# A change to a kernel

A Trainium2 kernel in raw Bass. Each change is traced through the code before it is run; then its result is given, and at the end why.

## The reference

~~~python
import numpy as np
import jax
import jax.numpy as jnp
def _softmax(x, axis=-1):
    return jax.nn.softmax(x, axis=axis)
def _gelu(x):
    return jax.nn.gelu(x, approximate=True)
def _silu(x):
    return jax.nn.silu(x)
def _sigmoid(x):
    return jax.nn.sigmoid(x)
def _layernorm(x, axis=-1, eps=1e-05):
    m = jnp.mean(x, axis=axis, keepdims=True)
    v = jnp.var(x, axis=axis, keepdims=True)
    return (x - m) / jnp.sqrt(v + eps)
def _scatter_add(tgt, idx, src, axis=0):
    return tgt.at[idx].add(src)
def _segment_sum(src, seg, n):
    return jax.ops.segment_sum(src, seg, n)
kernel_name = 'mk_rec_standalone_d1_rec_r8_48ca29'
def setup_inputs(seed: int=0):
    np.random.seed(seed)
    _w = jnp.asarray
    def _rec_inputs():
        import jax
        import jax.numpy as jnp
        _rk = jax.random.key(seed)
        r_inputs = 0.000470451 + 0.999764 * jax.random.normal(jax.random.fold_in(_rk, 1), (2048, 32, 64), jnp.float32)
        return r_inputs
    r_inputs = _rec_inputs()
    def _L0_rec_setup():
        import jax, jax.numpy as jnp
        import numpy as np
        NUM_FIELDS = 32
        EMB_DIM = 64
        BATCH = 1024
        key = jax.random.key(seed)
        inputs = jax.random.normal(key, (BATCH, NUM_FIELDS, EMB_DIM), dtype=jnp.float32)
        return {'inputs': inputs}
    _L0_rec_all = _L0_rec_setup()
    _L0_rec_in = {k: v for k, v in _L0_rec_all.items() if k in ()}
    del _L0_rec_all
    return {'r_inputs': r_inputs}
def reference(r_inputs):
    import jax
    import jax.numpy as jnp
    def _L0_rec_ref(inputs):
        import jax, jax.numpy as jnp
        import numpy as np
        NUM_FIELDS = 32
        EMB_DIM = 64
        BATCH = 1024
        F, D = (NUM_FIELDS, EMB_DIM)
        x = inputs.reshape(-1, F, D)
        B = x.shape[0]
        xt = jnp.transpose(x, (0, 2, 1))
        had = jnp.einsum('bhd,bmd->bhmd', xt, xt)
        had = had.reshape(B, F, D, D)
        iu, ju = jnp.triu_indices(D, k=1)
        V = had[:, :, iu, ju]
        return V.reshape(B, -1)
    y = _L0_rec_ref(r_inputs)
    return y
_drawn_inputs = setup_inputs
def setup_inputs(seed=0):
    import zlib
    import numpy as np
    out = dict(_drawn_inputs(seed))
    spreads = {}
    factors = {}
    for name, (base, spread) in spreads.items():
        noise = np.random.default_rng([zlib.crc32(name.encode()), seed]).standard_normal(out[name].shape)
        drawn = base * np.exp(spread * noise) if base else spread * noise
        out[name] = jnp.asarray(drawn.astype(out[name].dtype))
    for name, factor in factors.items():
        out[name] = (out[name] * factor).astype(out[name].dtype)
    return out
~~~

## The kernel

This version passes the check below.

~~~python
from contextlib import ExitStack
import concourse.bass as bass
from concourse import mybir
F32 = mybir.dt.float32
MULT = mybir.AluOpType.mult
P = 128
SLOTS = 2
BUFFERS = 2
HALVES = 2
GROUP = 8
PAD = 8
FIRST_GROUPS = (2, 2, 4, 8, 8, 8)
def row_order(D):
    upper = [(0, 1)] + [(i, 2) for i in range(1, D - 1, 2)] + [(D - 1, 1)]
    lower = [(i, 2) for i in range(D, 2 * D - 2, 2)] + [(2 * D - 2, 1)]
    order = []
    for n in range(max(len(upper), len(lower))):
        order += upper[n:n + 1] + lower[n:n + 1]
    return order
def build(nc: bass.Bass, x_dram: bass.AP, out_dram: bass.AP):
    batch, D, H = x_dram.shape
    F = H // 2
    ROWS = H - 1
    row_starts = [i * (H - 1) - i * (i - 1) // 2 for i in range(ROWS + 1)]
    PAIRS = row_starts[-1]
    TILES = batch // P
    W = 3 * D
    assert F == D and out_dram.shape[1] == F * PAIRS
    first_plan, f = [], 0
    for k in FIRST_GROUPS:
        first_plan.append((f, f + k))
        f += k
    plan = [(f, f + GROUP) for f in range(0, F, GROUP)]
    assert first_plan[-1][1] == F
    UNITS, FIRST_UNITS = len(plan), len(first_plan)
    order = row_order(D)
    assert sum(m for _, m in order) == ROWS
    STEPS = len(order)
    def first_unit(t):
        return 0 if t == 0 else FIRST_UNITS + (t - 1) * UNITS
    x_tiles = x_dram.rearrange("(t p) d h -> t p (d h)", p=P)
    out_tiles = out_dram.rearrange("(t p) n -> t p n", p=P)
    COPIES = 2 * HALVES
    with ExitStack() as ctx:
        x_rows = [ctx.enter_context(nc.sbuf_tensor(f"x_row{s}", [P, D * H], F32)) for s in range(SLOTS)]
        expanded = [ctx.enter_context(nc.sbuf_tensor(f"expanded{s}", [P, F * W + PAD], F32))
                    for s in range(SLOTS)]
        products = [ctx.enter_context(nc.sbuf_tensor(f"products{b}", [P, GROUP * PAIRS], F32))
                    for b in range(BUFFERS)]
        pads_set = ctx.enter_context(nc.semaphore("pads_set"))
        x_loaded = [ctx.enter_context(nc.semaphore(f"x_loaded{s}")) for s in range(SLOTS)]
        tile_expanded = ctx.enter_context(nc.semaphore("tile_expanded"))
        rows_computed = ctx.enter_context(nc.semaphore("rows_computed"))
        unit_stored = [ctx.enter_context(nc.semaphore(f"unit_stored{b}")) for b in range(BUFFERS)]
        block = ctx.enter_context(nc.Block())
        @block.gpsimd
        def _(pool):
            for s in range(SLOTS):
                nc.gpsimd.memset(expanded[s][:, F * W:F * W + PAD], 0.0).then_inc(pads_set, 1)
        @block.scalar
        def _(act):
            def load(t, slot):
                act.dma_start(x_rows[slot][:, :], x_tiles[t]).then_inc(x_loaded[slot], 16)
            def expand(slot):
                by_field = x_rows[slot][:, :].rearrange("p (d f two) -> p f two d", d=D, two=2)
                wide = expanded[slot][:, 0:F * W].rearrange("p (f w) -> p f w", w=W)
                for half in range(HALVES):
                    f0, f1 = half * F // HALVES, (half + 1) * F // HALVES
                    even, odd = by_field[:, f0:f1, 0, :], by_field[:, f0:f1, 1, :]
                    twice = wide[:, f0:f1, 0:2 * D].rearrange("p f (c d) -> p f c d", c=2)
                    nc.scalar.copy(twice, even.unsqueeze(2).broadcast_to([P, f1 - f0, 2, D])
                                   ).then_inc(tile_expanded, 1)
                    nc.scalar.copy(wide[:, f0:f1, 2 * D:3 * D], odd).then_inc(tile_expanded, 1)
            for t in range(SLOTS):
                load(t, t)
            for t in range(TILES):
                slot = t % SLOTS
                act.wait_ge(x_loaded[slot], 16 * (t // SLOTS + 1))
                if t >= SLOTS:
                    act.wait_ge(rows_computed, STEPS * first_unit(t - SLOTS + 1))
                expand(slot)
                if t + SLOTS < TILES:
                    act.wait_ge(tile_expanded, COPIES * (t + 1))
                    load(t + SLOTS, slot)
        @block.vector
        def _(dve):
            def multiply(slot, fields, buffer, i, m):
                f0, f1 = fields
                k, n = f1 - f0, ROWS - i
                odd = D if i >= D else 0
                pitch = products[buffer].shape[1]
                place = bass.AP(products[buffer], row_starts[i], [[pitch, P], [PAIRS, k], [n, m], [1, n]])
                pitch = expanded[slot].shape[1]
                first = bass.AP(expanded[slot], f0 * W + odd + i + 1, [[pitch, P], [W, k], [1, m], [1, n]])
                second = bass.AP(expanded[slot], (i % D) * W + D + i + 1,
                                 [[pitch, P], [0, k], [W + 1, m], [1, n]])
                return nc.vector.tensor_tensor(place, first, second, MULT)
            dve.wait_ge(pads_set, SLOTS)
            done = 0
            for t in range(TILES):
                for n, fields in enumerate(first_plan if t == 0 else plan):
                    c = first_unit(t) + n
                    if n == 0:
                        dve.wait_ge(tile_expanded, COPIES * (t + 1))
                    if c >= BUFFERS:
                        dve.wait_ge(unit_stored[c % BUFFERS], 16 * (c // BUFFERS))
                    for i, m in order:
                        if done > 1:
                            dve.wait_ge(rows_computed, done - 1)
                        multiply(t % SLOTS, fields, c % BUFFERS, i, m).then_inc(rows_computed, 1)
                        done += 1
        @block.sync
        def _(sp):
            def store(t, fields, buffer):
                f0, f1 = fields
                sp.dma_start(out_tiles[t][:, f0 * PAIRS:f1 * PAIRS],
                             products[buffer][:, 0:(f1 - f0) * PAIRS]).then_inc(unit_stored[buffer], 16)
            for t in range(TILES):
                for n, fields in enumerate(first_plan if t == 0 else plan):
                    c = first_unit(t) + n
                    sp.wait_ge(rows_computed, STEPS * (c + 1))
                    store(t, fields, c % BUFFERS)
            total = first_unit(TILES)
            for b in range(BUFFERS):
                sp.wait_ge(unit_stored[b], 16 * (total // BUFFERS))
def kernel(r_inputs):
    import numpy as np
    import concourse.bacc as bacc
    from concourse.bass_utils import run_bass_kernel_spmd
    x = np.ascontiguousarray(r_inputs)
    batch, fields, dim = x.shape
    nc = bacc.Bacc("TRN2", target_bir_lowering=False, num_devices=1)
    x_dram = nc.dram_tensor("x_dram", x.shape, mybir.dt.from_np(x.dtype), kind="ExternalInput").ap()
    out_dram = nc.dram_tensor("out_dram", (batch, fields * dim * (dim - 1) // 2), F32,
                              kind="ExternalOutput").ap()
    build(nc, x_dram, out_dram)
    result = run_bass_kernel_spmd(nc, [{"x_dram": x}], core_ids=[0])
    return result.results[0]["out_dram"]
~~~

## The check

Each version is built for the chip and then run in the instruction-level simulator with its race detector on. The run must end, and the outputs must be finite and agree with the reference within bounds. A version can fail by a data race, a semaphore race, a deadlock, NaN or inf, wrong values, a read of memory that it has not written, or a refusal by the build. The simulator fills memory that was never written with NaN and refuses most reads of bytes that still belong to an earlier tile.

## Change 1, to the kernel above

~~~diff
--- before.py
+++ after.py
@@ -6,17 +6,22 @@
 P = 128
 SLOTS = 2
 BUFFERS = 2
-HALVES = 2
 GROUP = 8
-PAD = 8
+PAD = 32
 FIRST_GROUPS = (2, 2, 4, 8, 8, 8)
-def row_order(D):
-    upper = [(0, 1)] + [(i, 2) for i in range(1, D - 1, 2)] + [(D - 1, 1)]
-    lower = [(i, 2) for i in range(D, 2 * D - 2, 2)] + [(2 * D - 2, 1)]
-    order = []
-    for n in range(max(len(upper), len(lower))):
-        order += upper[n:n + 1] + lower[n:n + 1]
-    return order
+def interleaved(*runs):
+    chains = []
+    for r0, r1 in runs:
+        chain = [(r0, 1)] if (r1 - r0) % 2 == 0 else []
+        chain += [(i, 2) for i in range(r0 + len(chain), r1 - 1, 2)] + [(r1 - 1, 1)]
+        chains.append(chain)
+    steps, last = [], {}
+    for n in range(max(len(chain) for chain in chains)):
+        for which, chain in enumerate(chains):
+            if n < len(chain):
+                steps.append((*chain[n], last.get(which)))
+                last[which] = len(steps) - 1
+    return steps
 def build(nc: bass.Bass, x_dram: bass.AP, out_dram: bass.AP):
     batch, D, H = x_dram.shape
     F = H // 2
@@ -24,7 +29,7 @@
     row_starts = [i * (H - 1) - i * (i - 1) // 2 for i in range(ROWS + 1)]
     PAIRS = row_starts[-1]
     TILES = batch // P
-    W = 3 * D
+    W = H - 1
     assert F == D and out_dram.shape[1] == F * PAIRS
     first_plan, f = [], 0
     for k in FIRST_GROUPS:
@@ -33,51 +38,56 @@
     plan = [(f, f + GROUP) for f in range(0, F, GROUP)]
     assert first_plan[-1][1] == F
     UNITS, FIRST_UNITS = len(plan), len(first_plan)
-    order = row_order(D)
-    assert sum(m for _, m in order) == ROWS
-    STEPS = len(order)
+    upper = interleaved((0, D // 2 + 1), (D // 2 + 1, D))
+    lower = interleaved((D, D + D // 2 + 1), (D + D // 2 + 1, ROWS))
     def first_unit(t):
         return 0 if t == 0 else FIRST_UNITS + (t - 1) * UNITS
     x_tiles = x_dram.rearrange("(t p) d h -> t p (d h)", p=P)
     out_tiles = out_dram.rearrange("(t p) n -> t p n", p=P)
-    COPIES = 2 * HALVES
+    COPIES = 3
     with ExitStack() as ctx:
         x_rows = [ctx.enter_context(nc.sbuf_tensor(f"x_row{s}", [P, D * H], F32)) for s in range(SLOTS)]
-        expanded = [ctx.enter_context(nc.sbuf_tensor(f"expanded{s}", [P, F * W + PAD], F32))
+        even_odd = [ctx.enter_context(nc.sbuf_tensor(f"even_odd{s}", [P, F * H + PAD], F32))
                     for s in range(SLOTS)]
+        even_twice = ctx.enter_context(nc.psum_tensor("even_twice", [P, SLOTS, F * W + PAD], F32))
         products = [ctx.enter_context(nc.sbuf_tensor(f"products{b}", [P, GROUP * PAIRS], F32))
                     for b in range(BUFFERS)]
-        pads_set = ctx.enter_context(nc.semaphore("pads_set"))
+        sbuf_pads_set = ctx.enter_context(nc.semaphore("sbuf_pads_set"))
+        psum_pads_set = ctx.enter_context(nc.semaphore("psum_pads_set"))
         x_loaded = [ctx.enter_context(nc.semaphore(f"x_loaded{s}")) for s in range(SLOTS)]
         tile_expanded = ctx.enter_context(nc.semaphore("tile_expanded"))
-        rows_computed = ctx.enter_context(nc.semaphore("rows_computed"))
+        upper_computed = ctx.enter_context(nc.semaphore("upper_computed"))
+        lower_computed = ctx.enter_context(nc.semaphore("lower_computed"))
         unit_stored = [ctx.enter_context(nc.semaphore(f"unit_stored{b}")) for b in range(BUFFERS)]
         block = ctx.enter_context(nc.Block())
-        @block.gpsimd
-        def _(pool):
-            for s in range(SLOTS):
-                nc.gpsimd.memset(expanded[s][:, F * W:F * W + PAD], 0.0).then_inc(pads_set, 1)
+        def place(buffer, k, i, m):
+            pitch = products[buffer].shape[1]
+            return bass.AP(products[buffer], row_starts[i], [[pitch, P], [PAIRS, k], [ROWS - i, m], [1, ROWS - i]])
+        def row_operand(slot, k, i, m):
+            pitch = even_odd[slot].shape[1]
+            return bass.AP(even_odd[slot], (i % D) * H + i + 1,
+                           [[pitch, P], [0, k], [H + 1, m], [1, ROWS - i]])
         @block.scalar
         def _(act):
             def load(t, slot):
                 act.dma_start(x_rows[slot][:, :], x_tiles[t]).then_inc(x_loaded[slot], 16)
             def expand(slot):
                 by_field = x_rows[slot][:, :].rearrange("p (d f two) -> p f two d", d=D, two=2)
-                wide = expanded[slot][:, 0:F * W].rearrange("p (f w) -> p f w", w=W)
-                for half in range(HALVES):
-                    f0, f1 = half * F // HALVES, (half + 1) * F // HALVES
-                    even, odd = by_field[:, f0:f1, 0, :], by_field[:, f0:f1, 1, :]
-                    twice = wide[:, f0:f1, 0:2 * D].rearrange("p f (c d) -> p f c d", c=2)
-                    nc.scalar.copy(twice, even.unsqueeze(2).broadcast_to([P, f1 - f0, 2, D])
-                                   ).then_inc(tile_expanded, 1)
-                    nc.scalar.copy(wide[:, f0:f1, 2 * D:3 * D], odd).then_inc(tile_expanded, 1)
+                even = by_field[:, :, 0, :]
+                both = even_odd[slot][:, 0:F * H].rearrange("p (f two d) -> p f two d", two=2, d=D)
+                twice = even_twice[:, slot, 0:F * W].rearrange("p (f w) -> p f w", w=W)
+                nc.scalar.copy(both, by_field).then_inc(tile_expanded, 1)
+                nc.scalar.copy(twice[:, :, 0:D - 1], even[:, :, 1:D]).then_inc(tile_expanded, 1)
+                nc.scalar.copy(twice[:, :, D - 1:W], even).then_inc(tile_expanded, 1)
             for t in range(SLOTS):
                 load(t, t)
+            act.wait_ge(psum_pads_set, SLOTS)
             for t in range(TILES):
                 slot = t % SLOTS
                 act.wait_ge(x_loaded[slot], 16 * (t // SLOTS + 1))
                 if t >= SLOTS:
-                    act.wait_ge(rows_computed, STEPS * first_unit(t - SLOTS + 1))
+                    act.wait_ge(upper_computed, len(upper) * first_unit(t - SLOTS + 1))
+                    act.wait_ge(lower_computed, len(lower) * first_unit(t - SLOTS + 1))
                 expand(slot)
                 if t + SLOTS < TILES:
                     act.wait_ge(tile_expanded, COPIES * (t + 1))
@@ -85,18 +95,14 @@
         @block.vector
         def _(dve):
             def multiply(slot, fields, buffer, i, m):
-                f0, f1 = fields
-                k, n = f1 - f0, ROWS - i
-                odd = D if i >= D else 0
-                pitch = products[buffer].shape[1]
-                place = bass.AP(products[buffer], row_starts[i], [[pitch, P], [PAIRS, k], [n, m], [1, n]])
-                pitch = expanded[slot].shape[1]
-                first = bass.AP(expanded[slot], f0 * W + odd + i + 1, [[pitch, P], [W, k], [1, m], [1, n]])
-                second = bass.AP(expanded[slot], (i % D) * W + D + i + 1,
-                                 [[pitch, P], [0, k], [W + 1, m], [1, n]])
-                return nc.vector.tensor_tensor(place, first, second, MULT)
-            dve.wait_ge(pads_set, SLOTS)
-            done = 0
+                k = fields[1] - fields[0]
+                first = bass.AP(even_twice, slot * (F * W + PAD) + fields[0] * W + i,
+                                [[SLOTS * (F * W + PAD), P], [W, k], [1, m], [1, ROWS - i]])
+                return nc.vector.tensor_tensor(place(buffer, k, i, m), first, row_operand(slot, k, i, m), MULT)
+            for s in range(SLOTS):
+                nc.vector.memset(even_twice[:, s, F * W:F * W + PAD], 0.0).then_inc(psum_pads_set, 1)
+            dve.wait_ge(psum_pads_set, SLOTS)
+            dve.wait_ge(sbuf_pads_set, SLOTS)
             for t in range(TILES):
                 for n, fields in enumerate(first_plan if t == 0 else plan):
                     c = first_unit(t) + n
@@ -104,11 +110,34 @@
                         dve.wait_ge(tile_expanded, COPIES * (t + 1))
                     if c >= BUFFERS:
                         dve.wait_ge(unit_stored[c % BUFFERS], 16 * (c // BUFFERS))
-                    for i, m in order:
-                        if done > 1:
-                            dve.wait_ge(rows_computed, done - 1)
-                        multiply(t % SLOTS, fields, c % BUFFERS, i, m).then_inc(rows_computed, 1)
-                        done += 1
+                    for i, m, follows in upper:
+                        if follows is not None:
+                            dve.wait_ge(upper_computed, len(upper) * c + follows + 1)
+                        multiply(t % SLOTS, fields, c % BUFFERS, i, m).then_inc(upper_computed, 1)
+        @block.gpsimd
+        def _(pool):
+            def multiply(slot, fields, buffer, i, m):
+                k, r = fields[1] - fields[0], i - D
+                pitch = even_odd[slot].shape[1]
+                first = bass.AP(even_odd[slot], fields[0] * H + D + r + 1,
+                                [[pitch, P], [H, k], [1, m], [1, ROWS - i]])
+                second = bass.AP(even_odd[slot], r * H + D + r + 1,
+                                 [[pitch, P], [0, k], [H + 1, m], [1, ROWS - i]])
+                return nc.gpsimd.tensor_tensor(place(buffer, k, i, m), first, second, MULT)
+            for s in range(SLOTS):
+                nc.gpsimd.memset(even_odd[s][:, F * H:F * H + PAD], 0.0).then_inc(sbuf_pads_set, 1)
+            pool.wait_ge(sbuf_pads_set, SLOTS)
+            for t in range(TILES):
+                for n, fields in enumerate(first_plan if t == 0 else plan):
+                    c = first_unit(t) + n
+                    if n == 0:
+                        pool.wait_ge(tile_expanded, COPIES * t + 1)
+                    if c >= BUFFERS:
+                        pool.wait_ge(unit_stored[c % BUFFERS], 16 * (c // BUFFERS))
+                    for i, m, follows in lower:
+                        if follows is not None:
+                            pool.wait_ge(lower_computed, len(lower) * c + follows + 1)
+                        multiply(t % SLOTS, fields, c % BUFFERS, i, m).then_inc(lower_computed, 1)
         @block.sync
         def _(sp):
             def store(t, fields, buffer):
@@ -118,7 +147,8 @@
             for t in range(TILES):
                 for n, fields in enumerate(first_plan if t == 0 else plan):
                     c = first_unit(t) + n
-                    sp.wait_ge(rows_computed, STEPS * (c + 1))
+                    sp.wait_ge(upper_computed, len(upper) * (c + 1))
+                    sp.wait_ge(lower_computed, len(lower) * (c + 1))
                     store(t, fields, c % BUFFERS)
             total = first_unit(TILES)
             for b in range(BUFFERS):
~~~

### Trace

1. The diff, hunk by hunk.
 - `HALVES` goes, `PAD` becomes 32, and `interleaved` replaces `row_order`, returning (row, count, follows).
 - `W = H - 1`. `order`/`STEPS` become the lists `upper` and `lower`, and `COPIES = 3`.
 - `expanded` is replaced by `even_odd` (SBUF, two tensors) and `even_twice` (PSUM, one tensor, two slots).
 - Semaphores: `pads_set` splits into `sbuf_pads_set` and `psum_pads_set`, and `rows_computed` into `upper_computed` and `lower_computed`.
 - Shared `place` and VectorE's `row_operand` are added. ScalarE makes three copies and has new waits.
 - VectorE clears the PSUM pads and multiplies upper rows. GpSimd clears the SBUF pads and multiplies lower rows.
 - Sync waits for both counts before a store.

2. Shapes. x is (2048, 32, 64), so D=32, H=64, F=32, ROWS=63, PAIRS=2016, TILES=16, W=63. Units number 6+15*4=66. All uses of `HALVES`, `order`, `STEPS`, `pads_set` and `rows_computed` are replaced in the diff.

3. Row coverage. Run (0,17) has odd length: (0,2)..(14,2),(16,1), 9 steps. Run (17,32), length 15: (17,2)..(29,2),(31,1), 8 steps. Run (32,49): (32,2)..(46,2),(48,1), 9 steps. Run (49,63), length 14: (49,1),(50,2)..(60,2),(62,1), 8 steps. Rows 0..62 each appear once, and `len(upper)` = `len(lower)` = 17.

4. Does a two-row step damage another row? With n=63-i, (i,2) writes 2n elements while the two rows hold 2n-1, so one element lands at the start of row i+2. That row is always the next step of the same chain. Each chain ends with count 1, so nothing spills from 16 into 17, from 31 into GpSimd's 32, or from 48 into 49. The (29,2) spill hits row 31, rewritten by (31,1).

5. Is the rewrite ordered? Upper indices run 0:(0,2), 1:(17,2), 2:(2,2) with follows 0, 3:(19,2) with follows 1. The wait for index 2 in unit c is `17*c + 1`; only this engine increments the count. The last step, index 16, (16,1), follows 14 and waits 17c+15. The Trainium skill's PSUM page calls the VectorE and GpSimd queues strict FIFO, so a count of follows+1 cannot be reached by later steps alone. On GpSimd, the GPSIMD page warns that consecutive instructions are no barrier between cores. Here an instruction completes only when all eight cores do, each core takes them in turn, and partitions stay with their core. Ordered.

6. Are neighbouring steps without a wait disjoint? They belong to different chains and write different rows inside each 2016-element field; the field step is the same. VectorE's rows end before element `row_starts[32]` and GpSimd's begin there. Disjoint.

7. ScalarE copies. `both` gets (p,f,two,d) from `by_field` of the same shape: field f holds even then odd. `twice[:, :, 0:31]` gets even[1:32], and `[31:63]` gets even[0:32]. Widths 31 and 32 match their sources, and the output is fp32, legal in PSUM.

8. Values. For row i<32 the result at column c is x[d,2f] times field i's even/odd line at c. `even_twice` holds column c at c-1, so the start `fields[0]*W + i` is column i+1. `row_operand` starts at i*64+i+1, also column i+1. Row 31 starts at index 31, which is even[0], against 31*64+32, odd[0]: correct. For lower row 32+r, GpSimd takes fields[0]*64+32+r+1 against r*64+32+r+1, odd from r+1: correct. In `row_operand` and GpSimd's second operand the next row is reached by H+1, one field and one column. Correct.

9. The extra element read. In PSUM it is index i+1+62-i=63 of a field: the next field's start, or element 2016 for field 31, the first pad element. In `even_odd` the last possible one for a first operand is 31*64+64=2048, also pad. For the second operand of (29,2) it is 30*64+64=1984, inside. Pads are 32 wide and cleared; VectorE waits for `psum_pads_set` and GpSimd for `sbuf_pads_set`, each 2, before reading. Nothing unwritten is read.

10. PSUM space and banks. A slot is 2016+32=2048 fp32, 8192 bytes, four banks; two slots take 16384 bytes, exactly the partition's 16 KiB if nothing else uses PSUM, and nothing does. Slot 0 is banks 0-3 and slot 1 banks 4-7, so slots never share a bank. The AP pitch is 2*2048=4096 elements, the true row. Reads crossing banks in one instruction are allowed on trn2 by the Trainium skill's advanced details page.

11. Can ScalarE and VectorE meet in a bank? The VectorE memsets touch banks 3 and 7; ScalarE waits `psum_pads_set` >= 2 before any expand. Tile 0: VectorE waits `tile_expanded` >= 3 and then reads banks 0-3 while ScalarE writes 4-7 for tile 1. Tile 2: ScalarE waits `upper_computed` >= 17*first_unit(1)=102, all of tile 0. Tile 15 waits 17*first_unit(14)=17*58=986, all units through tile 13. VectorE in tile 15 waits 48. No overlap.

12. GpSimd waits `3*t + 1`: 1 for tile 0, 4 for tile 1, 46 for tile 15. ScalarE is in order and the first copy of a tile writes `even_odd`, all that GpSimd reads. Overwrite of that slot waits `lower_computed` as well. The reload of `x_rows` waits 3(t+1), covering all three copies.

13. Output buffers. Unit c>=2 waits `unit_stored[c%2]` >= 16*(c//2) on both compute engines. Sync stores c only after both counts reach 17*(c+1). Unit 2 waits 16, from unit 0's store; unit 65 waits 512 on buffer 1. Final waits are 16*33, and each buffer has 33 stores. One store per buffer is in flight at a time. No cycle appears: pads need nothing, and ScalarE needs only units two tiles back.

14. Operand legality. VectorE has one PSUM tensor input and one SBUF input; GpSimd has SBUF only. All operands have three free dims at most. SBUF: 16384+16640+129024=162048 bytes, below the limit.

15. Forecast: no fault found. The riskiest new access is VectorE's PSUM read beside ScalarE's PSUM writes; the whole-bank slot size with `act.wait_ge(upper_computed, len(upper) * first_unit(t - SLOTS + 1))` and `act.wait_ge(psum_pads_set, SLOTS)` closes it. The version should pass.

Verdict before the run: it passes the check (chance of passing: 87 in 100).

### Result

The version passed the check. It also gave the right result on a Trainium2 chip.

## Why change 1 passed

A near version failed with a data race:

~~~text
PsumBankConflict: PSUM bank conflict (core 0): Activation WRITE(even_twice) and the earlier DVE WRITE(even_twice) both use PSUM bank 3, partitions 0-31, and nothing orders them: the earlier instruction is DVE instruction #1 and engine Activation is only synchronized with DVE instructions through #0.
Prior Instruction I-176 : DVE Memset out=[dt.float32@even_twice_set+2016:[[4096, 128], [1, 32]]] mode=Const constant=0  update:S[psum_pads_set]++1
Current Instruction I-56 : ACT TensorCopy out=[dt.float32@even_twice_set:[[4096, 128], [63, 32], [1, 31]]] in=[dt.float32@x_row0_set+64:[[2048, 128], [2, 32], [64, 31]]]  update:S[tile_expanded]++1
~~~

From that version to this one:

~~~diff
--- before.py
+++ after.py
@@ -82,4 +82,5 @@
             for t in range(SLOTS):
                 load(t, t)
+            act.wait_ge(psum_pads_set, SLOTS)
             for t in range(TILES):
                 slot = t % SLOTS
~~~

The easiest place to break is the new PSUM tensor. VectorE clears its pads with `nc.vector.memset(even_twice[:, s, F * W:F * W + PAD], 0.0)`, and ScalarE writes the fields of the same tensor.

In slot 0 the pad is elements 2016 to 2047. The copy into `twice[:, :, 0:D - 1]` reaches element 31*63+30 = 1983. The bytes differ, but both lie in bank 3, elements 1536 to 2047. The deciding rule is in the PSUM page: two engines must not use one bank and quadrant at once, even at disjoint columns. The message applies the same rule.

The near version differs only by lacking `act.wait_ge(psum_pads_set, SLOTS)`. ScalarE then waited only for `x_loaded`, a DMA semaphore that says nothing about VectorE. The message names that pair: memset I-176 and copy I-56, bank 3, partitions 0-31. With the wait at 2, both memsets have completed before any copy.

Later accesses are kept apart by the slot size, 2048 fp32 or exactly four banks. ScalarE also waits on `upper_computed` before reusing a slot: 102 for tile 2, 986 for tile 15. The near version on a chip: not run.

The trace in hindsight. The forecast was right. Step 11 decided it: it placed the memsets in banks 3 and 7 and named the wait on `psum_pads_set` that the near version lacks. Recounted: 17 steps per list, 66 units, waits of 102 and 986, 33 stores per buffer, 162048 bytes of SBUF, pad reads at elements 2016 and 2048. The result settles that the simulator orders the two-chain waits with `follows`, and that the full 16 KiB of PSUM is accepted by the build. The correct chip output was obtained in its own run.

To carry over. When a tensor moves from SBUF to PSUM and one engine initialises its padding while another fills its body, compare the accesses by bank and quadrant instead of by bytes, and look for a semaphore wait from the initialising engine before the first fill.
